# A change to a kernel

A Trainium2 kernel in raw Bass. Each change is traced through the code before it is run; then its result is given, and at the end why.

## The inputs

From the reference program:

~~~python
kernel_name = 'mk_decoder_preln_d1_seqx_r2_9cd521'
~~~

The reference program's inputs, by name, type and shape:

~~~text
x: float32 [2, 2048, 512]
ctx_1024: float32 [2, 77, 512]
mask_BxS2_ik0: int32 [2, 77]
L0_attn_Wq: float32 [1024, 512]
L0_attn_Wk: float32 [1024, 512]
L0_attn_Wv: float32 [1024, 512]
L0_attn_Wo: float32 [512, 1024]
L0_attn_rel_bias: float32 [32, 16]
L0_xattn_Wq: float32 [512, 512]
L0_xattn_bq: float32 [512]
L0_xattn_Wk: float32 [512, 512]
L0_xattn_bk: float32 [512]
L0_xattn_Wv: float32 [512, 512]
L0_xattn_bv: float32 [512]
L0_xattn_Wo: float32 [512, 512]
L0_xattn_bo: float32 [512]
L0_ffn_routing_token: float32 [512]
L0_ffn_gamma_light: float32 [512]
L0_ffn_w1_light: float32 [512, 256]
L0_ffn_b1_light: float32 [256]
L0_ffn_w2_light: float32 [256, 512]
L0_ffn_b2_light: float32 [512]
L0_ffn_gamma_heavy: float32 [512]
L0_ffn_w1_heavy: float32 [512, 2048]
L0_ffn_b1_heavy: float32 [2048]
L0_ffn_w2_heavy: float32 [2048, 512]
L0_ffn_b2_heavy: float32 [512]
~~~

## The kernel

This version passes the check below. Parts that the changes do not touch are left out, as marked.

~~~python
from contextlib import ExitStack
import concourse.bass as bass
from concourse import mybir
F32 = mybir.dt.float32
F32R = mybir.dt.float32r
I32 = mybir.dt.int32
U32 = mybir.dt.uint32
ALU = mybir.AluOpType
ACT = mybir.ActivationFunctionType
AX = mybir.AxisListType
P = 128
NB, S, D = 2, 2048, 512
H, DK = 16, 64
INNER = H * DK
KT = D // P
NT = S // P
BUCKETS, MAX_DIST = 32, 128
EPS = 1e-5
NH = NB * H
QW = 1024
QBLK = S // QW
# ... lines 22 to 24 left out
NEAR = 3 * P
# ... lines 26 to 28 left out
BLOCKS = S // 512
LOOKBACK = 2 * P
def near_columns(step):
    qb, kt = divmod(step, NT)
    first = (kt - 1) * P
    a = max(first, qb * QW, 0)
    b = min(first + NEAR, (qb + 1) * QW)
    return (a - qb * QW, b - qb * QW, a - first) if a < b else None
def segments(step):
    qb, kt = divmod(step, NT)
    near = near_columns(step)
    if near is None:
        return [(0, QW, "after" if kt * P < qb * QW else "before")]
    a, b, _ = near
    parts = [(0, a, "before"), (b, QW, "after"), (a, b, "near")]
    return [p for p in parts if p[0] < p[1]]
NEAR_STEPS = [s for s in range(STEPS) if near_columns(s)]
N_NEAR = len(NEAR_STEPS)
PROJ_GROUPS = {4 * tb + 1 + i: (tb, i) for tb in range(BLOCKS) for i in range(3)}
# ... lines 48 to 58 stand in the diff
        return 0, NT - 1 - LAST_MAX + g
    return 1, g - FIRST_MAX
def attention(nc, io, scr):
    with ExitStack() as c:
        def sb(name, shape, dt=F32):
            return c.enter_context(nc.sbuf_tensor(name, shape, dt))
# ... lines 65 to 67 left out
        xn_lo = sb("xn_lo", [P, KT, S], F32R)
        stacks = sb("stacks", [P, 2, 4, S], F32R)
        QA, KA, QB, KX = range(4)
        first_keys = sb("first_keys", [P, 2, LOOKBACK], F32R)
# ... lines 72 to 78 stand in the diff
        near_bias = sb("near_bias", [P, 2, NEAR])
        near_s = sb("near_s", [P, 2, NEAR])
        far_bias = sb("far_bias", [P, 2, 4])
# ... lines 82 to 85 left out
        sums = sb("sums", [P, 512])
        stats = sb("stats", [P, 2, 6])
        moments = sb("moments", [P, 2, 2])
        rstd = sb("rstd", [P, 2, 2])
        expo = sb("expo", [P, 1])
        ident = sb("ident", [P, P])
# ... lines 92 to 99 stand in the diff
        x_in = c_q[:, 0:2 * D].rearrange("p (a d) -> p a d", d=D)
        xn = c_q[:, 2 * D:4 * D].rearrange("p (a d) -> p a d", d=D)
        v_out = c_k[:, :].rearrange("p (a n) -> p a n", n=INNER)
        bucket = c_d[0:BUCKETS, 0:RT]
        rtab = c_d[0:H, RT:2 * RT]
        wv_in = probs[:, :, :].rearrange("p a (b n) -> p (a b) n", n=1024)
        wv_hi = stacks[:, 1, 0:2, :].rearrange("p a (b n) -> p (a b) n", n=1024)
        wv_lo = stacks[:, 0, 0:2, :].rearrange("p a (b n) -> p (a b) n", n=1024)
        ps = c.enter_context(nc.psum_tensor("ps", [P, 8, 512], F32))
        SC, PV, PB, MX = 0, 4, 5, 6
# ... lines 110 to 117 stand in the diff
        s["xn_stored"] = tuple(sem(f"a_xn_stored_{q}") for q in range(NT // 4))
        s["xn_ready"] = tuple(sem(f"a_xn_ready_{q}") for q in range(BLOCKS))
        block = c.enter_context(nc.Block())
        x_rows = io["x"].rearrange("b (t p) d -> (b t) p d", p=P)
        scr_v = scr["v"].rearrange("b h p t e -> (b h) p t e")
        scr_ctx = scr["ctx"].rearrange("b h e s -> (b h) e s")
        def past(engine, name, value):
            if not isinstance(value, int) or value > 0:
                engine.wait_ge(name, value)
        def heads(engine, head):
            head(-2, -1, 0)
            head(-1, -1, 1)
            head(0, 0, 0)
            with engine.Fori(0, NH // 2 - 2) as j:
                head(j * 2 + 1, j, 1)
                head(j * 2 + 2, j + 1, 0)
            for n in range(NH - 3, NH):
                head(n, n // 2, n % 2)
        def parts(n):
            inside = not isinstance(n, int)
            carry = inside or n > 0
            own = inside or n >= 0
            nxt = inside or -1 <= n < NH - 1
            prep = inside or n < NH - 2
            return carry, own, nxt, prep
        def has_max(n, g):
            _, own, nxt, _ = parts(n)
            return own if g <= LAST_MAX else nxt
        @block.gpsimd
        def _(pool):
            pool.memset(ones[:], 1.0)
            pool.memset(expo[:], -0.5)
            pool.memset(ident[:], 0.0).then_inc(s["zeros"], 1)
            for side in range(2):
                pool.memset(stacks[0:64, side, QB, :].bitcast(F32), 0.0)
                pool.memset(first_keys[0:64, side, :].bitcast(F32), 0.0).then_inc(s["zeros"], 1)
            pool.wait_ge(s["zeros"], 3)
# ... lines 155 to 163 left out
            def head(n, k, side):
                carry, own, nxt, prep = parts(n)
                if prep:
                    pool.wait_ge(s["w_hi"], n + 3)
                    pool.tensor_tensor(w_lo[:], w_in[:], w_hi[:].bitcast(F32), ALU.subtract).then_inc(s["w_split"], 1)
                if not own:
                    return
                for st in range(STEPS):
# ... lines 172 to 174 left out
                    pool.wait_ge(s["exped"], n * STEPS + st + 1)
                    pr = probs[:, st % PT_RING, :]
                    if kt == 1:
                        past(pool, s["sum_out"], 2 * n + qb - 1)
                        pool.tensor_tensor(acc[:, qb, :], probs[:, (st - 1) % PT_RING, :], pr, ALU.add).then_inc(s["summed"], 2)
                    else:
                        pool.wait_ge(s["summed"], n * STEPS + st)
                        pool.tensor_tensor(acc[:, qb, :], acc[:, qb, :], pr, ALU.add).then_inc(s["summed"], 1)
            heads(pool, head)
        @block.sync
        def _(sp):
# ... lines 186 to 190 left out
            for n in s["xn_stored"] + s["vstored"]:
                sp.sem_inc(n, 1)
            def store_rows(group):
                cols = slice(group * 512, (group + 1) * 512)
                sp.wait_ge(s["xlo"], group * 4 + 4)
                sp.dma_start(scr["xn"][0][:, :, cols], xn_hi[:, :, cols].bitcast(F32)).then_inc(s["xn_stored"][group], 16)
                sp.dma_start(scr["xn"][1][:, :, cols], xn_lo[:, :, cols].bitcast(F32)).then_inc(s["xn_stored"][group], 16)
# ... lines 198 to 208 left out
            sp.dma_start(scr["rtab"], rtab).then_inc(s["bias_stored"], 16)
            sp.dma_start(scr["rconst"], rconst[:]).then_inc(s["bias_stored"], 16)
            sp.wait_ge(s["bias_stored"], 32)
            sp.dma_start(scr["near"], bass.AP(scr["rtab_h"], P - 1, [[RT, H], [-1, P], [1, NEAR]])).then_inc(s["near_tab"], 16)
            norms(1, 0)
            sp.wait_ge(s["near_tab"], 16)
            for side in range(2):
                sp.wait_ge(s["vstored"][side], NB * 16 * NT // 2 + 1)
            for q in range(BLOCKS):
# ... lines 218 to 225 stand in the diff
                    cols = slice(tb * 512, (tb + 1) * 512)
                    sp.wait_ge(s["k_hi"], 4 * m + tb + 1)
                    sp.wait_ge(s["step_lo"], 4 * m + tb + 1)
                    sp.dma_start(stacks[:, side, KX, cols].bitcast(F32), c_k[:, cols]).then_inc(s["fill_max"], 16)
                    sp.dma_start(stacks[:, side, QA, cols].bitcast(F32), c_q[:, cols]).then_inc(s["fill_max"], 16)
                for tb in range(BLOCKS):
                    cols = slice(tb * 512, (tb + 1) * 512)
                    own = slice(LOOKBACK + tb * 512, LOOKBACK + (tb + 1) * 512)
                    for half in range(2):
# ... lines 235 to 240 stand in the diff
                    q0 = qb * QW + half * 512
                    sp.dma_start(scr_ctx[n, :, q0:q0 + 512], ctx_out[64 * half:64 * half + 64, :]).then_inc(s["ctx_stored"], 16)
            def xn_block(tb, reload):
                if reload:
                    cols = slice(tb * 512, (tb + 1) * 512)
                    sp.wait_ge(s["proj"], 4 * H - BLOCKS + tb + 1)
                    sp.dma_start(xn_hi[:, :, cols].bitcast(F32), scr["xn"][0][:, :, cols]).then_inc(s["xn_ready"][tb], 16)
                    sp.dma_start(xn_lo[:, :, cols].bitcast(F32), scr["xn"][1][:, :, cols]).then_inc(s["xn_ready"][tb], 16)
                else:
                    sp.sem_inc(s["xn_ready"][tb], 32)
            def head(n, side, h_next=None, h_weights=None, reload=False):
                carry, own, nxt, prep = parts(n)
                if nxt:
                    fill(n + 1, 1 - side)
                    past(sp, s["pved"], n * STEPS)
                    sp.dma_start(v_head[:, 1 - side, :, :], scr_v[n + 1]).then_inc(s["v_in"][1 - side], 16)
                    sp.dma_start(near_bias[:, 1 - side, :], scr["near"][h_next]).then_inc(s["near_in"][1 - side], 16)
                    sp.dma_start(far_bias[:, 1 - side, :], scr["rconst"][h_next].partition_broadcast(P)).then_inc(s["far_in"][1 - side], 16)
                if h_weights is not None:
                    sp.wait_ge(s["w_split"], n + 3)
                    sp.dma_start(w_in[:], io["wqk"][h_weights]).then_inc(s["w_in"], 16)
# ... lines 262 to 276 stand in the diff
            head(-2, 0, None, 1)
            head(-1, 1, 0, 2)
            head(0, 0, 1, 3)
            with sp.Fori(0, H // 2 - 2) as j:
# ... lines 281 to 283 left out
            head(H - 3, 1, H - 2, 0, reload=True)
            head(H - 2, 0, H - 1, 1)
            head(H - 1, 1, 0, 2)
            with sp.Fori(0, H // 2 - 2) as j:
                n = j * 2 + H
                head(n, 0, j * 2 + 1, j * 2 + 3)
                head(n + 1, 1, j * 2 + 2, j * 2 + 4)
            head(NH - 4, 0, H - 3, H - 1)
# ... lines 292 to 297 stand in the diff
        def _(pe):
            pe.wait_ge(s["consts_in"], 48)
            pe.matmul(ps[0:H, MX, :], rb_in[:], bucket, start=True, stop=True).then_inc(s["bias_mm"], 1)
# ... lines 301 to 304 left out
            with pe.Fori(0, NB) as b:
                def turn(t):
# ... lines 307 to 310 left out
                    for k in range(KT):
                        mm = pe.transpose(ps[:, t % 2, k * P:(k + 1) * P], xn[:, t % 2, k * P:(k + 1) * P], ident[:])
# ... lines 313 to 327 left out
                for t in range(NT + 1):
                    if t < NT:
                        turn(t)
                    if t >= 1:
# ... lines 332 to 347 stand in the diff
                for a in range(PIECE * piece, PIECE * (piece + 1)):
                    kk, wi, xi = TERMS[a]
                    mm = pe.matmul(ps[:, PB, :], w[wi][:, kk, :], xs[xi][:, kk, tb * 512:(tb + 1) * 512],
                                   start=a == 0, stop=a == len(TERMS) - 1)
                if piece == 2:
                    mm.then_inc(s["proj"], 1)
            def max_half(n, side, g, pair, i):
                late, qt = max_tile(g)
                m, mside = (n + 1, 1 - side) if late else (n, side)
                if i == 0:
                    if late and g == FIRST_MAX and pair == 0:
                        pe.wait_ge(s["fill_max"], FILLS_MAX * (m + 1))
                    past(pe, s["max_done"], NT * 2 * m + 2 * qt + pair)
# ... lines 361 to 363 left out
                if i == 1:
                    mm.then_inc(s["maxed"], 1)
            def score(side, st, half, kind):
# ... lines 367 to 375 left out
            def row_tiles(n, side, g, which, own, base):
# ... lines 377 to 381 left out
                if base and which == 1:
                    mm.then_inc(s["scored"], 1)
            def value(n, k, side, st):
# ... lines 385 to 387 left out
                if kt == 0:
                    past(pe, s["ctx_raw"], 2 * n + qb)
                for half in range(2):
                    mm = pe.matmul(ps[64 * half:64 * half + 64, PV, :], v_head[:, side, kt, :],
# ... lines 392 to 398 stand in the diff
            def head(n, k, side):
                carry, own, nxt, prep = parts(n)
                for g in range(GROUPS):
                    start = g % HALF_GROUPS == 0
                    if own:
                        past(pe, s["exped"], n * STEPS + 2 * g - 1)
                        if g == 0:
                            pe.wait_ge(s["fill_score"], FILLS_SCORE * (n + 1))
                        if start:
                            pe.wait_ge(s["neg_in"], 16 * (2 * n + g // HALF_GROUPS + 1))
                    row_tiles(n, side, g, 0, own, own and not start)
                    for which in range(2):
                        if not own:
                            continue
                        if which == 1:
                            past(pe, s["exped"], n * STEPS + 2 * g)
                        st = 2 * g + which
                        if start:
                            for half in range(2):
                                score(side, st, half, "first")
                        for half in range(2):
                            mm = score(side, st, half, "high")
                        if start or which == 0:
# ... lines 422 to 436 stand in the diff
                        value(n, k, side, 2 * g - 1)
                    elif carry and g == 0:
                        value(n - 1, None, 1 - side, STEPS - 2)
                        value(n - 1, None, 1 - side, STEPS - 1)
                    if g in SUM_GROUPS:
# ... lines 442 to 456 stand in the diff
            act.copy(rtab, ps[0:H, MX, :]).then_inc(s["bias_table"], 1)
            act.wait_ge(s["wv_in"], 16)
            act.copy(wv_hi, wv_in).then_inc(s["wv_hi"], 1)
            with act.Fori(0, NB) as b:
                def hi(t):
# ... lines 462 to 465 left out
                    act.copy(xn_hi[:, :, t * P:(t + 1) * P], ps[:, t % 2, :].rearrange("p (k n) -> p k n", k=KT)).then_inc(s["xhi"], 1)
                def vout(t):
                    g = b * NT + t
                    act.wait_ge(s["vstored"][t % 2], b * (8 * NT) + 16 * (t // 2) + 1)
                    for half in range(2):
                        act.wait_ge(s["vps"], 2 * g + half + 1)
                        act.copy(v_out[:, t % 2, half * 512:(half + 1) * 512], ps[:, 2 + (2 * t + half) % 4, :]).then_inc(s["vout"], 1)
                def store(t):
                    act.wait_ge(s["vout"], (b * NT + t) * 2 + 2)
                    act.dma_start(scr["v"][1 - b, :, :, t, :].rearrange("h p e -> p h e"),
# ... lines 476 to 480 left out
                        vout(t - 1)
                        store(t - 1)
            def split_w(m):
# ... lines 484 to 501 stand in the diff
                act.copy(sums[:], ps[:, PB, :]).then_inc(s["sum_out"], 1)
            def values_out(n, qb):
                act.wait_ge(s["pved"], n * STEPS + NT * (qb + 1))
                past(act, s["ctx_stored"], 32 * (2 * n + qb))
                act.copy(ctx_out[:], ps[:, PV, :]).then_inc(s["ctx_raw"], 1)
            def exp(n, k, side, st):
                act.wait_ge(s["scored"], n * STEPS + st + 1)
                if st == 0:
                    act.wait_ge(s["far_in"][side], k * 16 + 16)
                past(act, s["pved"], n * STEPS + st - PT_RING + 1)
                past(act, s["summed"], n * STEPS + st - PT_RING + 1)
                sc = ps[:, SC + 2 * (st % 2):SC + 2 * (st % 2) + 2, :].rearrange("p a n -> p (a n)")
                if st in NEAR_STEPS:
                    act.wait_ge(s["biased"], n * N_NEAR + NEAR_STEPS.index(st) + 1)
                for a, z, which in segments(st):
                    if which == "near":
                        ins = act.activation(probs[:, st % PT_RING, a:z], near_s[:, st % 2, 0:z - a], ACT.Exp)
                    else:
                        bias = {"before": far_bias[:, side, 1:2], "after": far_bias[:, side, 0:1]}[which]
                        ins = act.activation(probs[:, st % PT_RING, a:z], sc[:, a:z], ACT.Exp, bias=bias)
                ins.then_inc(s["exped"], 1)
# ... lines 523 to 534 stand in the diff
                            step_hi(n + 2, tb)
                        if tb == BLOCKS - 1 and nxt:
# ... lines 537 to 542 stand in the diff
                        values_out(n, 0)
                    if g in SUM_GROUPS:
                        qb = SUM_GROUPS[g]
                        if own if qb == 0 else carry:
                            sums_out(n if qb == 0 else n - 1, qb)
            heads(act, head)
            values_out(NH - 1, 1)
            sums_out(NH - 1, 1)
        @block.vector
        def _(dve):
# ... lines 553 to 557 left out
            dve.tensor_tensor(wv_lo, wv_in, wv_hi.bitcast(F32), ALU.subtract).then_inc(s["wv_lo"], 1)
            with dve.Fori(0, NB) as b:
                def stat(t):
# ... lines 561 to 564 left out
                    dve.sem_inc(s["held"], 1)
# ... lines 566 to 568 left out
                def norm(t):
# ... lines 570 to 573 left out
                    dve.tensor_scalar(xn[:, t % 2, :], x_in[:, t % 2, :], moments[:, t % 2, 0:1], rstd[:, t % 2, 1:2],
                                      ALU.subtract, ALU.mult).then_inc(s["xn"], 1)
                def lo(t):
                    g = b * NT + t
                    dve.wait_ge(s["xhi"], g + 1)
                    dve.tensor_tensor(xn_lo[:, :, t * P:(t + 1) * P], ps[:, t % 2, :].rearrange("p (k n) -> p k n", k=KT),
                                      xn_hi[:, :, t * P:(t + 1) * P].bitcast(F32), ALU.subtract).then_inc(s["xlo"], 1)
# ... lines 581 to 590 left out
            dve.memset(c_d[64:128, 0:LOOKBACK], 0.0).then_inc(s["lead"], 1)
            dve.wait_ge(s["lead"], 1)
            def largest(n, side, g, pair):
# ... lines 594 to 596 left out
                dve.wait_ge(s["maxed"], at + 1)
                dve.tensor_reduce(maxes[:, qt, pair:pair + 1], ps[:, MX:MX + 2, :], AX.XY, ALU.max).then_inc(s["max_done"], 1)
            def guards(m, k, side, half):
                q = slice(half * 8, half * 8 + 8)
                dve.wait_ge(s["max_done"], NT * 2 * m + NT * (half + 1))
                dve.tensor_reduce(max_q[:, q], maxes[:, q, :], AX.X, ALU.max).then_inc(s["neg1"], 1)
# ... lines 603 to 612 stand in the diff
                a, z, j0 = near_columns(st)
                dve.wait_ge(s["scored"], n * STEPS + st + 1)
                if st == 0:
# ... lines 616 to 679 stand in the diff
    return [x for v in s.values() for x in (v if isinstance(v, tuple) else (v,))]
TB = 4
NTILES = NB * NT
# ... lines 683 to 690 left out
def middle(nc, io, scr, out):
    with ExitStack() as c:
        def sb(name, shape, dt=F32):
            return c.enter_context(nc.sbuf_tensor("m_" + name, shape, dt))
# ... lines 695 to 713 left out
        ctx = sb("ctx", [P, 2, INNER // P, P])
# ... lines 715 to 733 left out
        ident = sb("ident", [P, P])
        ps = c.enter_context(nc.psum_tensor("m_ps", [P, 8, 512], F32))
# ... lines 736 to 766 left out
        def _(sp):
# ... lines 768 to 770 left out
            sp.dma_start(mask_i[:], io["mask"].partition_broadcast(P)).then_inc(s["weights_kv"], 16)
            sp.dma_start(bv[:], io["bv"].partition_broadcast(CL)).then_inc(s["weights_kv"], 16)
            for t in range(2):
                sp.dma_start(ctx[:, t, :, :], scr_ctx[0, t]).then_inc(s["ctx_in"][t], 16)
# ... lines 775 to 777 left out
            for dst, name in ROWS_1:
                sp.dma_start(dst[:], io[name].partition_broadcast(P)).then_inc(s["weights_1"], 16)
            for dst, name in LOADS_2:
                sp.dma_start(dst[:], io[name]).then_inc(s["weights_2"], 16)
            for dst, name in ROWS_2:
                sp.dma_start(dst[:], io[name].partition_broadcast(P)).then_inc(s["weights_2"], 16)
            def iteration(j, a, here, last=False):
                side = a % 2
                if here(0) and not last:
                    sp.wait_ge(s["ctx_lo"], j + 1)
                    sp.dma_start(ctx[:, side, :, :], scr_ctx[(j + 2) // NT, (j + 2) % NT]).then_inc(s["ctx_in"][side], 16)
                if here(2):
                    sp.wait_ge(s["r3"], j - 1)
                    sp.dma_start(scr_r3[j - 2], r3[:, side, :]).then_inc(s["r3_stored"][side], 16)
                    if a == 1:
                        sp.dma_start(scr["s"][(j - 5) // TB], sdot[:]).then_inc(s["s_stored"], 16)
# ... lines 794 to 811 left out
        def _(pool):
            pool.memset(expo[:], -0.5)
            pool.memset(k2[:], 0.0).then_inc(s["zero"], 1)
            pool.memset(ident[:], 0.0).then_inc(s["zero"], 1)
# ... lines 816 to 827 left out
            def iteration(j, a, here):
                if here(0):
                    pool.wait_ge(s["ctx_hi"], j + 1)
                    pool.tensor_tensor(ctx_lo[:, a % 2, :, :], ctx[:, a % 2, :, :], ctx_hi[:, a % 2, :, :].bitcast(F32), ALU.subtract).then_inc(s["ctx_lo"], 1)
                if a == 2 and here(2):
                    pool.wait_ge(s["v2"], NB)
                    if known(j - 2):
                        pool.wait_ge(s["o2mm"], j - 2)
                        pool.sem_inc(s["held_pool"], 1)
# ... lines 837 to 967 left out
        def _(act):
# ... lines 969 to 978 left out
            act.copy(wo_hi[:], wo[:]).then_inc(s["wo_hi"], 1)
            def iteration(j, a, here):
                if here(0):
# ... lines 982 to 984 left out
                    act.copy(ctx_hi[:, a % 2, :, :], ctx[:, a % 2, :, :]).then_inc(s["ctx_hi"], 1)
                if here(2):
                    for m in range(CM):
# ... lines 988 to 990 left out
                        act.copy(pt[:, HPT * m:HPT * (m + 1), :], ps[0:CL, TP + m % 2, :].rearrange("p (k n) -> p k n", n=P)).then_inc(s["pt"], 1)
# ... lines 992 to 1030 left out
        def _(dve):
# ... lines 1032 to 1044 left out
                dve.sem_inc(s["held"], 1)
# ... lines 1046 to 1048 left out
            def iteration(j, a, here):
# ... lines 1050 to 1077 left out
                if here(2):
# ... lines 1079 to 1103 left out
                    dve.tensor_scalar(r3[:, a % 2, :], xn3[:, a % 2, :], sq[:, 1:2], float(D) ** 0.5, ALU.mult, ALU.mult).then_inc(s["r3"], 1)
# ... lines 1105 to 1121 left out
def routed(nc, io, scr, out, index):
    with ExitStack() as c:
        def sb(name, shape, dt=F32):
            return c.enter_context(nc.sbuf_tensor("r_" + name, shape, dt))
# ... lines 1126 to 1143 left out
        rows = sb("rows", [P, S])
# ... lines 1145 to 1147 left out
        own = sb("own", [P, P])
        edge_own, edge = sb("edge_own", [P, NB]), sb("edge", [P, NB])
        over, tie, pick = (sb(n, [P, NB, NT]) for n in ("over", "tie", "pick"))
        run, place, zeros = (sb(n, [P, NB, NT]) for n in ("run", "place", "zeros"))
# ... lines 1152 to 1160 left out
        ident, ones = sb("ident", [P, P]), sb("ones", [P, P])
        ps = c.enter_context(nc.psum_tensor("r_ps", [P, 8, 512], F32))
# ... lines 1163 to 1172 left out
        def spread(ap):
            return ap.unsqueeze(2).to_broadcast([P, NB, NT])
        @block.sync
        def _(sp):
            for b in range(NB):
                sp.dma_start(s_max[:, b, 0:NT].rearrange("p (q t) -> p q t", t=TB),
                             scr["s"].rearrange("(b q) p t -> b p q t", b=NB)[b]).then_inc(s["s_in"], 16)
            for dst, name in LOADS:
                sp.dma_start(dst[:], io[name]).then_inc(s["weights"], 16)
            for dst, name in ROWS:
                sp.dma_start(dst[:], io[name].partition_broadcast(P)).then_inc(s["weights"], 16)
        @block.gpsimd
        def _(pool):
            pool.memset(ones[:], 1.0)
            pool.memset(zeros[:], 0.0)
            pool.memset(ident[:], 0.0).then_inc(s["zero"], 1)
# ... lines 1189 to 1193 left out
            for b in range(NB):
                pool.wait_ge(s["index"], b + 1)
                for t in range(HT):
                    pool.indirect_dma_start(r3[:, b, t, :], None, scr["r3"], bass.IndirectOffsetOnAxis(index[b][t][:, 0:1], 0)).then_inc(s["gathered"][b], 16)
# ... lines 1198 to 1205 left out
        def _(pe):
# ... lines 1207 to 1218 left out
            for lv in range(LEVELS):
                pe.wait_ge(s["en"], lv + 1)
                pe.matmul(ps[:, 0, 0:1], own[:], enough[:], start=True, stop=True).then_inc(s["en_mm"], 1)
# ... lines 1222 to 1269 left out
        def _(act):
# ... lines 1271 to 1280 left out
            act.copy(rows[:], ps[:, 4:8, :].rearrange("p a n -> p (a n)")).then_inc(s["bcr"], 1)
            act.wait_ge(s["weights"], N_LOADS)
            for b in range(NB):
                for t in range(HT):
                    act.wait_ge(s["tr"], HT * b + t + 1)
                    act.copy(turned[:, :, t * P:(t + 1) * P], ps[:, t % 2, :].rearrange("p (k n) -> p k n", k=KT)).then_inc(s["trt"], 1)
# ... lines 1287 to 1290 left out
        def _(dve):
# ... lines 1292 to 1301 left out
            with dve.Fori(0, N_ITERS // UNROLL) as r:
                for i in (r * UNROLL + u for u in range(UNROLL)):
                    dve.tensor_tensor(low[:], s_max[:], neg_a[:].unsqueeze(2).to_broadcast([P, NB, NT + 1]), ALU.min).then_inc(s["low"], 1)
                    dve.wait_ge(s["low"], i + 1)
                    dve.tensor_tensor(dif[:], low[:, :, 0:NT], spread(low[:, :, NT]), ALU.subtract).then_inc(s["dif"], 1)
# ... lines 1307 to 1309 left out
                    dve.scalar_tensor_tensor(neg_a[:], logs[:], ROUTE_EPS, low[:, :, NT], ALU.mult, ALU.add).then_inc(s["neg_a"], 1)
                    dve.wait_ge(s["neg_a"], i + 1)
                dve.sem_inc(s["m3"], 1)
            dve.tensor_tensor(low[:, :, 0:NT], s_max[:, :, 0:NT], spread(neg_a[:]), ALU.subtract).then_inc(s["kept"], 1)
# ... lines 1314 to 1319 left out
            dve.tensor_tensor(score[:], ex[:], kept[:], ALU.mult).then_inc(s["score"], 1)
            dve.wait_ge(s["score"], 1)
            dve.tensor_scalar(weight[:], score[:], -1.0, 1.0, ALU.mult, ALU.add).then_inc(s["w"], 1)
# ... lines 1323 to 1327 left out
            for lv in range(LEVELS):
# ... lines 1329 to 1338 left out
                dve.tensor_scalar(found[:], ps[:, 0, 0:1], 1.0, -1.0, ALU.mult, ALU.add).then_inc(s["f1"], 1)
# ... lines 1340 to 1344 left out
            for b in range(NB):
                first = slice(b * P // NB, b * P // NB + 1)
# ... lines 1347 to 1352 left out
            dve.tensor_tensor(tie[:], score[:], spread(edge[:]), ALU.is_equal).then_inc(s["over"], 1)
# ... lines 1354 to 1360 left out
            dve.tensor_tensor(place[:], run[:], tot(2), ALU.subtract).then_inc(s["r2"], 1)
# ... lines 1362 to 1364 left out
            dve.tensor_tensor(place[:], run[:], spread(need[:]), ALU.add).then_inc(s["r3s"], 1)
# ... lines 1366 to 1368 left out
            dve.tensor_tensor(place[:], run[:], tie[:], ALU.mult).then_inc(s["r3s"], 1)
# ... lines 1370 to 1377 left out
            dve.tensor_tensor(place[:], run[:], tot(4), ALU.subtract).then_inc(s["p1"], 1)
# ... lines 1379 to 1381 left out
            dve.tensor_tensor(place[:], run[:], pick[:], ALU.mult).then_inc(s["p2"], 1)
# ... lines 1383 to 1402 left out
            for b in range(NB):
                dve.wait_ge(s["y_in"][b], 16 * HT)
                for t in range(HT):
# ... lines 1406 to 1409 left out
                    dve.scalar_tensor_tensor(y[:, b, t, :], r3[:, b, t, :], picked[:, b, t, 1:2], y[:, b, t, :], ALU.mult, ALU.add).then_inc(s["y"], 1)
# ... lines 1411 to 1413 left out
def program(nc, io, out):
    scr = {}
    index = [[nc.alloc_sbuf_tensor(f"index{b}{t}", [P, 1], I32) for t in range(HT)] for b in range(NB)]
    rt = nc.dram_tensor("scr_rtab", (H, RT), F32, kind="Internal")
    scr["rtab_h"] = rt
    scr["rtab"] = rt.ap()
    scr["rconst"] = nc.dram_tensor("scr_rconst", (H, 4), F32, kind="Internal").ap()
    scr["near"] = nc.dram_tensor("scr_near", (H, P, NEAR), F32, kind="Internal").ap()
# ... lines 1422 to 1427 stand in the diff
    clear(nc, middle(nc, io, scr, out))
    routed(nc, io, scr, out, index)
def kernel(**inputs):
# ... lines 1431 to 1436 left out
    wq = a["L0_attn_Wq"].reshape(H, DK, KT, P)
    wk = a["L0_attn_Wk"].reshape(H, DK, KT, P)
# ... lines 1439 to 1481 left out
    half = BUCKETS // 2
# ... lines 1483 to 1488 left out
~~~

## The check

Each version is built for the chip and then run in the instruction-level simulator with its race detector on. The run must end, and the outputs must be finite and agree with the reference within bounds. A version can fail by a data race, a semaphore race, a deadlock, NaN or inf, wrong values, a read of memory that it has not written, or a refusal by the build. The simulator fills memory that was never written with NaN and refuses most reads of bytes that still belong to an earlier tile.

## Change 1, to the kernel above

~~~diff
--- before.py
+++ after.py
@@ -48,11 +48,10 @@
 EVAC_GROUPS = {4 * tb + 3: tb for tb in range(BLOCKS)}
 SPLIT_GROUPS = {4 * (tb + 1) % GROUPS: tb for tb in range(BLOCKS)}
 FIRST_MAX, LAST_MAX = 3, 2
-TURN_GROUPS = {12: 0, 4: 1}
 SUM_GROUPS = {12: 0, 4: 1}
-RECIP_GROUPS = {13: (0, 0), 14: (0, 2), 5: (1, 0), 6: (1, 2)}
-PIECES = 4
-PIECE_COLS = 512 // PIECES
+RECIP_GROUPS = {13: 0, 5: 1}
+CONTEXT_GROUPS = {14: 0, 6: 1}
+PART = 2 * 512 // P
 FILLS_MAX, FILLS_SCORE = 16 * 2 * BLOCKS, 16 * (3 * BLOCKS + 1)
 def max_tile(g):
     if g <= LAST_MAX:
@@ -72,7 +71,6 @@
         c_q = sb("c_q", [P, S])
         c_k = sb("c_k", [P, S])
         c_d = sb("c_d", [P, LOOKBACK + S])
-        dk = sb("dk", [64, 512])
         v_head = sb("v_head", [P, 2, NT, DK])
         probs = sb("probs", [P, PT_RING, QW])
         acc = sb("acc", [P, QBLK, QW])
@@ -92,8 +90,9 @@
         ones = sb("ones", [P, DK])
         maxes = sb("maxes", [P, NT, 2])
         max_q = sb("max_q", [P, NT])
-        neg_max = sb("neg_max", [P, NT])
-        neg_row = sb("neg_row", [NT // 2, 2, P], F32R)
+        neg_max = sb("neg_max", [P, NT], F32R)
+        part = sb("part", [P, PART])
+        part_inv = sb("part_inv", [P, PART])
         rb_in = sb("rb_in", [BUCKETS, H])
         rb_t = sb("rb_t", [H, BUCKETS])
         rconst = sb("rconst", [H, 4])
@@ -110,8 +109,9 @@
         names = """const_ready consts_in bias_table bias_mm bias_stored wv_in wv_hi wv_lo stat
             moment rstd1 rstd2 xn turned xhi xlo vps vout w_in w_hi w_split
             proj q_hi k_own k_hi q_lo step step_hi step_lo fill_max fill_score
-            maxed max_done neg1 turn_in turn_done neg_ready neg_in
-            scored biased exped summed pved summ sum_out recip ctx_raw ctx near_tab held ctx_stored zeros lead""".split()
+            maxed max_done neg1 neg_ready neg_stored neg_in
+            scored biased exped summed pved summ sum_out spread recip recip_stored recip_in
+            ctx_raw ctx near_tab held ctx_stored zeros lead""".split()
         s = {n: sem("a_" + n) for n in names}
         for n in ("x_in", "vstored", "v_in", "near_in", "far_in"):
             s[n] = (sem(f"a_{n}_0"), sem(f"a_{n}_1"))
@@ -218,8 +218,12 @@
                 sp.sem_inc(s["xn_ready"][q], 32)
             def guard(m, side, half):
                 sp.wait_ge(s["neg_ready"], 2 * m + half + 1)
+                sp.sem_inc(s["held"], 1)
+                past(sp, s["neg_in"], 16 * (2 * m + half))
+                sp.dma_start(scr["neg"][half].rearrange("(p t) -> p t", p=P), neg_max[:, half * 8:half * 8 + 8].bitcast(F32)).then_inc(s["neg_stored"], 16)
+                sp.wait_ge(s["neg_stored"], 32 * m + 16 * half + 16)
                 sp.dma_start(stacks[0:1, side, QB, half * QW:(half + 1) * QW].bitcast(F32).rearrange("o (t p) -> o t p", p=P),
-                             neg_row[:, half, :].bitcast(F32)).then_inc(s["neg_in"], 16)
+                             scr["neg"][half].rearrange("(o p t) -> o t p", o=1, p=P), allow_slow_non_contiguous=True).then_inc(s["neg_in"], 16)
             def fill(m, side):
                 past(sp, s["scored"], (m - 1) * STEPS)
                 for tb in range(BLOCKS):
@@ -235,6 +239,19 @@
                         sp.dma_start(stacks[64 * half:64 * half + 64, side, KA, cols].bitcast(F32), c_d[0:64, own]).then_inc(s["fill_score"], 16)
                     sp.dma_start(stacks[64:128, side, QB, cols].bitcast(F32), c_q[0:64, cols]).then_inc(s["fill_score"], 16)
                 sp.dma_start(first_keys[64:128, side, :].bitcast(F32), c_k[64:128, 0:LOOKBACK]).then_inc(s["fill_score"], 16)
+            def divisors(n, qb):
+                sp.wait_ge(s["sum_out"], 2 * n + qb + 1)
+                for half in range(2):
+                    rows = slice(64 * half, 64 * half + 64)
+                    sp.dma_start(part[rows, :], sums[64 * half:64 * half + 1, :].rearrange("o (p c) -> o p c", c=PART)).then_inc(s["spread"], 16)
+                sp.wait_ge(s["recip"], 2 * n + qb + 1)
+                sp.sem_inc(s["held"], 1)
+                past(sp, s["recip_in"], 64 * n + 32 * qb)
+                sp.dma_start(scr["inv"][qb].rearrange("(p c) -> p c", c=PART), part_inv[:]).then_inc(s["recip_stored"], 16)
+                sp.wait_ge(s["recip_stored"], 32 * n + 16 * qb + 16)
+                for half in range(2):
+                    sp.dma_start(sums[64 * half:64 * half + 64, :],
+                                 scr["inv"][qb, half * 512:(half + 1) * 512].partition_broadcast(64)).then_inc(s["recip_in"], 16)
             def store_ctx(n, qb):
                 sp.wait_ge(s["ctx"], 2 * n + qb + 1)
                 for half in range(2):
@@ -262,15 +279,17 @@
                     xn_block(0, reload)
                 if own:
                     guard(n, side, 1)
+                if carry:
+                    divisors(n - 1, 1)
+                    store_ctx(n - 1, 1)
                 if h_weights is not None:
                     xn_block(1, reload)
-                if carry:
-                    store_ctx(n - 1, 1)
+                if nxt:
+                    guard(n + 1, 1 - side, 0)
                 if h_weights is not None:
                     xn_block(2, reload)
-                if nxt:
-                    guard(n + 1, 1 - side, 0)
                 if own:
+                    divisors(n, 0)
                     store_ctx(n, 0)
                 if h_weights is not None:
                     xn_block(3, reload)
@@ -292,6 +311,7 @@
             head(NH - 3, 1, H - 2)
             head(NH - 2, 0, H - 1)
             head(NH - 1, 1)
+            divisors(NH - 1, 1)
             store_ctx(NH - 1, 1)
             sp.wait_ge(s["ctx_stored"], NH * QBLK * 32)
         @block.tensor
@@ -332,16 +352,11 @@
                         values(t - 1)
             def project(m, tb, piece):
                 if piece == 0:
-                    past(pe, s["k_hi"], 4 * m + tb)
-                    past(pe, s["step"], 4 * m + tb)
+                    past(pe, s["step_lo"], 4 * m + tb)
                     if tb == 1:
                         past(pe, s["sum_out"], 2 * (m - 2))
                     if tb == 3:
                         past(pe, s["sum_out"], 2 * (m - 2) + 1)
-                    if tb == 1:
-                        past(pe, s["neg_ready"], 2 * (m - 2) + 2)
-                    if tb == 3:
-                        past(pe, s["neg_ready"], 2 * (m - 1) + 1)
                     if tb == 0:
                         pe.wait_ge(s["w_split"], m + 1)
                     pe.wait_ge(s["xn_ready"][tb], (m + 1) * 32)
@@ -392,7 +407,9 @@
                                    probs[:, st % PT_RING, half * 512:(half + 1) * 512],
                                    start=kt == 0, stop=kt == NT - 1)
                 mm.then_inc(s["pved"], 1)
-            def sum_of(n, qb):
+            def sum_of(n, qb, stepped):
+                pe.wait_ge(s["step_lo"], stepped)
+                past(pe, s["sum_out"], 2 * n + qb)
                 pe.wait_ge(s["summed"], n * STEPS + NT * (qb + 1))
                 pe.matmul(ps[0:64, PB, :], ones[:], acc[:, qb, 0:512], start=True, stop=True)
                 pe.matmul(ps[64:128, PB, :], ones[:], acc[:, qb, 512:1024], start=True, stop=True).then_inc(s["summ"], 1)
@@ -422,15 +439,6 @@
                             mm.then_inc(s["scored"], 1)
                     if prep and g in PROJ_GROUPS:
                         project(n + 2, *PROJ_GROUPS[g])
-                    if g in TURN_GROUPS:
-                        half = TURN_GROUPS[g]
-                        if own if half else nxt:
-                            m = n if half else n + 1
-                            pe.wait_ge(s["turn_in"], 2 * m + half + 1)
-                            if prep:
-                                pe.wait_ge(s["k_hi"], 4 * (n + 2) + g // 4)
-                                pe.wait_ge(s["step"], 4 * (n + 2) + g // 4)
-                            pe.transpose(ps[0:NT // 2, PB, 0:P], neg_max[:, half * 8:half * 8 + 8], ident[:]).then_inc(s["turn_done"], 1)
                     row_tiles(n, side, g, 1, own, own and not start)
                     if own and g > 0:
                         value(n, k, side, 2 * g - 2)
@@ -442,15 +450,13 @@
                         qb = SUM_GROUPS[g]
                         of = n if qb == 0 else n - 1
                         if own if qb == 0 else carry:
-                            if qb == 1 or nxt:
-                                pe.wait_ge(s["neg_ready"], 2 * (n if qb else n + 1) + qb + 1)
-                            sum_of(of, qb)
+                            sum_of(of, qb, 4 * (n + 2) + g // 4 if prep else 4 * NH)
             pe.wait_ge(s["vout"], NB * 2 * NT)
             heads(pe, head)
             pe.wait_ge(s["exped"], NH * STEPS)
             for st in (STEPS - 2, STEPS - 1):
                 value(NH - 1, None, 1, st)
-            sum_of(NH - 1, 1)
+            sum_of(NH - 1, 1, 4 * NH)
         @block.scalar
         def _(act):
             act.wait_ge(s["bias_mm"], 1)
@@ -484,18 +490,19 @@
                 act.wait_ge(s["w_in"], 16 * (m + 1))
                 past(act, s["proj"], 4 * m)
                 act.copy(w_hi[:], w_in[:]).then_inc(s["w_hi"], 1)
-            def take_out(m, tb):
+            def queries_out(m, tb):
                 cols = slice(tb * 512, (tb + 1) * 512)
                 act.wait_ge(s["proj"], 4 * m + tb + 1)
                 if tb == 0:
                     past(act, s["fill_max"], FILLS_MAX * m)
                     past(act, s["fill_score"], FILLS_SCORE * m)
                 act.copy(c_q[0:64, cols].bitcast(F32R), ps[0:64, PB, :]).then_inc(s["q_hi"], 1)
+            def keys_out(m, tb):
                 act.copy(c_d[64:128, LOOKBACK + tb * 512:LOOKBACK + (tb + 1) * 512], ps[64:128, PB, :]).then_inc(s["k_own"], 1)
-                act.copy(c_k[0:64, cols].bitcast(F32R), ps[64:128, PB, :]).then_inc(s["k_hi"], 1)
+                act.copy(c_k[0:64, tb * 512:(tb + 1) * 512].bitcast(F32R), ps[64:128, PB, :]).then_inc(s["k_hi"], 1)
             def step_hi(m, tb):
                 act.wait_ge(s["step"], 4 * m + tb + 1)
-                act.copy(c_d[0:64, LOOKBACK + tb * 512:LOOKBACK + (tb + 1) * 512].bitcast(F32R), dk[:]).then_inc(s["step_hi"], 1)
+                act.copy(c_d[0:64, LOOKBACK + tb * 512:LOOKBACK + (tb + 1) * 512].bitcast(F32R), ps[0:64, PB, :]).then_inc(s["step_hi"], 1)
             def sums_out(n, qb):
                 act.wait_ge(s["summ"], 2 * n + qb + 1)
                 past(act, s["ctx"], 2 * n + qb)
@@ -523,12 +530,12 @@
             def head(n, k, side):
                 carry, own, nxt, prep = parts(n)
                 for g in range(GROUPS):
+                    if g == 0 and prep:
+                        split_w(n + 2)
                     if own:
                         exp(n, k, side, 2 * g)
-                    if g == 0 and prep:
-                        split_w(n + 2)
                     if prep and g in EVAC_GROUPS:
-                        take_out(n + 2, EVAC_GROUPS[g])
+                        queries_out(n + 2, EVAC_GROUPS[g])
                     if g in SPLIT_GROUPS:
                         tb = SPLIT_GROUPS[g]
                         if tb < BLOCKS - 1 and prep:
@@ -537,6 +544,8 @@
                             step_hi(n + 1, tb)
                     if own:
                         exp(n, k, side, 2 * g + 1)
+                    if prep and g in EVAC_GROUPS:
+                        keys_out(n + 2, EVAC_GROUPS[g])
                     if g == 0 and carry:
                         values_out(n - 1, 1)
                     if g == HALF_GROUPS and own:
@@ -603,10 +612,8 @@
                 dve.wait_ge(s["neg1"], 2 * m + half + 1)
                 if half == 0:
                     dve.wait_ge(s["far_in"][side], k * 16 + 16)
-                dve.tensor_scalar(neg_max[:, q], max_q[:, q], -1.0, far_bias[:, side, 2:3], ALU.mult, ALU.subtract).then_inc(s["turn_in"], 1)
-            def rows(m, half):
-                dve.wait_ge(s["turn_done"], 2 * m + half + 1)
-                dve.tensor_copy(neg_row[:, half, :], ps[0:NT // 2, PB, 0:P]).then_inc(s["neg_ready"], 1)
+                past(dve, s["neg_stored"], 16 * (2 * m + half - 1))
+                dve.tensor_scalar(neg_max[:, q], max_q[:, q], -1.0, far_bias[:, side, 2:3], ALU.mult, ALU.subtract).then_inc(s["neg_ready"], 1)
             def near(n, k, side, st):
                 if st not in NEAR_STEPS:
                     return
@@ -616,64 +623,62 @@
                     dve.wait_ge(s["near_in"][side], k * 16 + 16)
                 sc = ps[:, SC + 2 * (st % 2):SC + 2 * (st % 2) + 2, :].rearrange("p a n -> p (a n)")[:, a:z]
                 dve.tensor_tensor(near_s[:, st % 2, 0:z - a], sc, near_bias[:, side, j0:j0 + z - a], ALU.add).then_inc(s["biased"], 1)
-            def low_parts(m, tb):
+            def queries_low(m, tb):
                 cols = slice(tb * 512, (tb + 1) * 512)
                 dve.wait_ge(s["q_hi"], 4 * m + tb + 1)
                 dve.tensor_tensor(c_q[64:128, cols].bitcast(F32R), ps[0:64, PB, :], c_q[0:64, cols], ALU.subtract).then_inc(s["q_lo"], 1)
+            def step(m, tb):
                 dve.wait_ge(s["k_hi"], 4 * m + tb + 1)
-                past(dve, s["step_lo"], 4 * m + tb)
-                dve.tensor_tensor(dk[:], ps[64:128, PB, :], c_d[64:128, tb * 512:(tb + 1) * 512], ALU.subtract).then_inc(s["step"], 1)
+                dve.wait_ge(s["q_lo"], 4 * m + tb + 1)
+                dve.tensor_tensor(ps[0:64, PB, :], ps[64:128, PB, :], c_d[64:128, tb * 512:(tb + 1) * 512], ALU.subtract).then_inc(s["step"], 1)
             def step_lo(m, tb):
                 cols = slice(tb * 512, (tb + 1) * 512)
                 dve.wait_ge(s["step_hi"], 4 * m + tb + 1)
-                dve.tensor_tensor(c_k[64:128, cols].bitcast(F32R), dk[:], c_d[0:64, LOOKBACK + tb * 512:LOOKBACK + (tb + 1) * 512],
+                dve.tensor_tensor(c_k[64:128, cols].bitcast(F32R), ps[0:64, PB, :], c_d[0:64, LOOKBACK + tb * 512:LOOKBACK + (tb + 1) * 512],
                                   ALU.subtract).then_inc(s["step_lo"], 1)
-            def reciprocals(n, qb, first):
-                if first == 0:
-                    dve.wait_ge(s["sum_out"], 2 * n + qb + 1)
-                for piece in (first, first + 1):
-                    cols = slice(piece * PIECE_COLS, (piece + 1) * PIECE_COLS)
-                    dve.reciprocal(sums[:, cols], sums[:, cols]).then_inc(s["recip"], 1)
+            def reciprocals(n, qb):
+                dve.wait_ge(s["spread"], 64 * n + 32 * qb + 32)
+                past(dve, s["recip_stored"], 32 * n + 16 * qb)
+                dve.reciprocal(part_inv[:], part[:]).then_inc(s["recip"], 1)
             def context(n, qb):
-                dve.wait_ge(s["recip"], (n * QBLK + qb + 1) * PIECES)
+                dve.wait_ge(s["recip_in"], 64 * n + 32 * qb + 32)
                 dve.wait_ge(s["ctx_raw"], 2 * n + qb + 1)
                 dve.tensor_tensor(ctx_out[:], ctx_out[:], sums[:], ALU.mult).then_inc(s["ctx"], 1)
             def head(n, k, side):
                 carry, own, nxt, prep = parts(n)
                 for g in range(GROUPS):
+                    stepped = None
+                    if g in SPLIT_GROUPS:
+                        tb = SPLIT_GROUPS[g]
+                        if tb < BLOCKS - 1 and prep:
+                            stepped = (n + 2, tb)
+                        if tb == BLOCKS - 1 and nxt:
+                            stepped = (n + 1, tb)
                     if has_max(n, g):
                         largest(n, side, g, 0)
                     if own:
                         near(n, k, side, 2 * g)
-                    if g in TURN_GROUPS:
-                        half = TURN_GROUPS[g]
-                        if own if half else nxt:
-                            rows(n if half else n + 1, half)
-                    if prep and g in EVAC_GROUPS:
-                        low_parts(n + 2, EVAC_GROUPS[g])
+                    if stepped:
+                        step(*stepped)
                     if own:
                         near(n, k, side, 2 * g + 1)
                     if has_max(n, g):
                         largest(n, side, g, 1)
+                    if stepped:
+                        step_lo(*stepped)
+                    if prep and g in EVAC_GROUPS:
+                        queries_low(n + 2, EVAC_GROUPS[g])
                     if g == FIRST_MAX + NT // 2 - 1 and nxt:
                         guards(n + 1, k + side, 1 - side, 0)
                     if g == LAST_MAX and own:
                         guards(n, k, side, 1)
-                    if g in SPLIT_GROUPS:
-                        tb = SPLIT_GROUPS[g]
-                        if tb < BLOCKS - 1 and prep:
-                            step_lo(n + 2, tb)
-                        if tb == BLOCKS - 1 and nxt:
-                            step_lo(n + 1, tb)
-                    if g in RECIP_GROUPS:
-                        qb, first = RECIP_GROUPS[g]
-                        if own if qb == 0 else carry:
-                            reciprocals(n if qb == 0 else n - 1, qb, first)
-                            if first:
-                                context(n if qb == 0 else n - 1, qb)
+                    for groups, act_on in ((RECIP_GROUPS, reciprocals), (CONTEXT_GROUPS, context)):
+                        if g in groups:
+                            qb = groups[g]
+                            if own if qb == 0 else carry:
+                                act_on(n if qb == 0 else n - 1, qb)
             heads(dve, head)
-            for first in (0, 2):
-                reciprocals(NH - 1, 1, first)
+            reciprocals(NH - 1, 1)
             context(NH - 1, 1)
     return all_of(s)
 def all_of(s):
@@ -1422,6 +1427,8 @@
     scr["v"] = nc.dram_tensor("scr_v", (NB, H, P, NT, DK), F32, kind="Internal").ap()
     scr["xn"] = nc.dram_tensor("scr_xn", (2, P, KT, S), F32, kind="Internal").ap()
     scr["ctx"] = nc.dram_tensor("scr_ctx", (NB, H, DK, S), F32, kind="Internal").ap()
+    scr["inv"] = nc.dram_tensor("scr_inv", (QBLK, QW), F32, kind="Internal").ap()
+    scr["neg"] = nc.dram_tensor("scr_neg", (QBLK, QW), F32, kind="Internal").ap()
     clear(nc, attention(nc, io, scr))
     scr["r3"] = nc.dram_tensor("scr_r3", (NB * S, D), F32, kind="Internal").ap()
     scr["s"] = nc.dram_tensor("scr_s", (NBLK, P, TB), F32, kind="Internal").ap()
~~~

### Trace

1. The hunks, in order.
   - Constants: `TURN_GROUPS`, `PIECES` and `PIECE_COLS` go; `RECIP_GROUPS` becomes 13→0 and 5→1; `CONTEXT_GROUPS` is 14→0 and 6→1; PART = 8.
   - Buffers: `dk` and `neg_row` go; `neg_max` becomes F32R; `part` and `part_inv` [128, 8] arrive.
   - Semaphores: `turn_in`/`turn_done` out; `neg_stored`, `spread`, `recip_stored`, `recip_in` in.
   - SP: `guard` goes through `scr["neg"]`; `divisors` is new; the order in `head` changes.
   - PE: `project` and `sum_of` get new waits on bank PB; the transposes go.
   - ACT: `split_w` moves up, `take_out` is split, and `step_hi` reads PB.
   - DVE: `rows` goes; `step` writes `ps[0:64, PB]`; reciprocals and context are rearranged.
   - DRAM: `scr["inv"]` and `scr["neg"]`, each (2, 1024).

2. Space. Per partition, 2048 bytes of `dk` and 1024 of `neg_row` go, and 64 bytes arrive. SBUF use shrinks. The attention list holds about 73 semaphores, under the 256 on the core, of which some are reserved.

3. Bank PB over one head. The printed groups imply 16 per head: projections of tb at 4tb+1..4tb+3, evacuation at 3, 7, 11, 15, split at 4, 8, 12 and 0 of the next head, sums at 4 and 12. Can `step` overwrite queries still being read? `dve.wait_ge(s["q_lo"], 4 * m + tb + 1)` follows DVE's own read, itself behind `q_hi`, ACT's read. The wait on `k_hi` covers both ACT reads of the upper half. So `ps[0:64, PB]` is free when `step` writes it.

4. After `step`, ACT's `step_hi` waits `step`, and DVE's `step_lo` waits `step_hi`; the read-after-write on DVE is thus behind a semaphore. The next `project` waits `step_lo` at 4m+tb: for m=2, tb=1 that is 9, the tb=0 chain of m=2. With tb=0 it is 8, reached at group 0 of head 0. All PB readers precede that value. The concurrent ACT key copies and DVE query read touch partitions 64-127 and 0-63 respectively; the PSUM page allows different quadrants of one bank.

5. Sums in the same bank. `sum_of(of, qb, 4 * (n + 2) + g // 4 ...)` waits for 4(n+2)+1 at g=4 and 4(n+2)+3 at g=12: exactly tb 0 and tb 2 finished. The next projection, tb=1 or tb=3, waits `sum_out` 2n or 2n+1, which is the sum just taken. In heads NH-2 and NH-1 the value is 4·NH; the last `step_lo` (m = NH-1, tb=3) comes at group 0 of head NH-2, so it is reached.

6. Can that PE wait deadlock with DVE? At g=4 DVE runs a max, near(8), `step`, the second max, `step_lo`. PE issues both scores and `row_tiles(n, side, g, 1, ...)` before `sum_of`, so DVE's inputs exist. ACT's `step_hi` sits after exp(8), whose bias DVE makes before `step`; `k_hi` was given at group 3. No cycle is found.

7. SP order. `xn_block(1)` now follows `divisors(n - 1, 1)` and `store_ctx`, whose `ctx` comes at DVE group 6, yet PE projects tb=1 at group 5. Does PE wait on that block? `xn_ready` starts at 32 and head -2 adds 32, so head n brings it to 32(n+4), while projection m=n+2 needs 32(n+3). It was supplied one head earlier. In the reload head the `proj` waits fall at groups 3, 7, 11 and 15; other SP waits fall, among other groups, at 2, 5, 6, 10, 13 and 14. The printed order is chronological apart from `guard(n, side, 1)`, which is ready at group 2 but stands behind `xn_block(0)` at 3; PE needs its data only at group 8.

8. `guard`. For m=1, half=0: `neg_ready` 3, `neg_in` 32 (both earlier loads done), then the store, `neg_stored` 48, then the load. DVE rewrites those columns after `neg_stored` 16, the (0,0) store. Values 16(2m+half-1) count the store of (m-1, half). The scratch is written as p·8+t and read as t, p, so row position t·128+p gets query p of tile t, as the transpose gave. Shapes are [1, 8, 128] on both sides. The four-byte runs are slow and are declared so; 1024 descriptors are far below 65,535. `neg_max` is written by DVE as F32R, so the rounding is kept.

9. `divisors`. `sums` rows 0 and 64 hold the two halves of the sums, since every row of a `ones` matmul is equal. Each becomes 64×8 in `part`; all 128 rows are written before `part_inv` is computed, because DVE waits `spread` 64n+32qb+32, both transfers. SP waits `recip` before storing, waits `recip_stored` 32n+16qb+16 before reading back, and the broadcasts overwrite `sums` only after both spread reads. The past on `recip_stored` frees `part_inv`; the past on `recip_in` frees `scr["inv"]`. For n=0, qb=1: spread 64, recip 2, recip_in past 32, stored 32, recip_in 64. All agree.

10. `context` waits `recip_in` and `ctx_raw`; ACT's next `sums_out` waits `ctx` 2n+qb, so it does not overwrite inverses in use. `sum_out` for qb=0 is given at ACT group 12, and DVE asks at group 13; for qb=1, groups 4 and 5. The tail runs `divisors(NH - 1, 1)` between ACT's last `sums_out` and DVE's last two calls, with matching counts.

11. `held` is now raised by SP as well as DVE. DVE's printed increment lies in the normalisation, before any `neg_ready`, and SP's first printed increment follows a wait on `neg_ready`. They are ordered, and no printed wait uses it.

12. ACT's earlier `split_w(n + 2)` waits `w_in` 16(n+3), loaded in SP's head n-1, and `proj` 4(n+2), already waited for by the group 15 evacuation. Neither depends on exp(n, 0). `keys_out` comes after the `fill` waits in `queries_out`, so its targets are free.

13. Operand legality: `step` and `step_lo` each have one PSUM and one SBUF input, and PSUM is written as fp32, both allowed by the PSUM page. The transfers touch only SBUF and DRAM.

14. Forecast: no fault has been followed to its end. The riskiest new access is `step` writing `ps[0:64, PB]` in the shared bank; the waits on `q_lo` and on `step_lo` in `project` and `sum_of` close it. Some doubt remains over left-out lines and the builder's view of the strided reload.

Verdict before the run: it passes the check (chance of passing: 84 in 100).

### Result

The version passed the check. It also gave the right result on a Trainium2 chip.

## Why change 1 passed

A near version deadlocked:

~~~text
DeadlockException: Deadlock detected!
simulate(): machine quiescent with 27 timeline(s) still parked — deadlock:
  Core 0: PE waits for DVE, DVE waits for SP, SP waits for PE.
  The program has branches, so an instruction said to be still to come may never run.
  Core 0: PE is stuck at I-3616 (Matmult, kernel.py:375): a_max_done (Sem132) is 454 and must be >= 455. DVE I-7903 (TensorReduce, kernel.py:605) adds 1 on each pass of its loop, and DVE is stuck in that loop at I-12569; 133 more instructions would add to it.
  Core 0: DVE is stuck at I-12569 (FusedRegOps, just before kernel.py:640): a_spread (Sem144) is 800 and must be >= 832. SP I-1407 (DMACopy, kernel.py:246) would add 16, 
~~~

From that version to this one (the hunks that bear on the fault; 4 others are left out):

~~~diff
--- before.py
+++ after.py
@@ -278,13 +280,13 @@
                 if own:
                     guard(n, side, 1)
-                if h_weights is not None:
-                    xn_block(1, reload)
                 if carry:
                     divisors(n - 1, 1)
                     store_ctx(n - 1, 1)
                 if h_weights is not None:
-                    xn_block(2, reload)
+                    xn_block(1, reload)
                 if nxt:
                     guard(n + 1, 1 - side, 0)
+                if h_weights is not None:
+                    xn_block(2, reload)
                 if own:
                     divisors(n, 0)
~~~

The easiest place to break is the SP issue order in the reload head. SP works through its queue in order, so a wait in `xn_block` holds every later `divisors`.

The near version issued `xn_block(1, reload)` before `divisors(n - 1, 1)`. Its message fits head 13 (`H - 3`, the only call with `reload=True`):
- DVE needs `a_spread` 832 = 64·12 + 32 + 32, which is `reciprocals(12, 1)` at group 5. It has 800.
- PE needs `a_max_done` 455 = 32·14 + 2·3 + 1, tile 3 of head 14, at group 6. DVE supplies it only after group 5.
- SP's own stuck instruction is cut off in the message. Of the printed SP waits on PE before those spread transfers, the only one still unmet with PE at group 6 is the `proj` wait in `xn_block(1)`, 4·16 − 4 + 2 = 62, which PE raises at group 7.

So PE waits for DVE, DVE for SP, SP for PE, as printed.

Here `divisors(n - 1, 1)` and `store_ctx(n - 1, 1)` stand before `xn_block(1, reload)`. The spread transfers go out once `sum_out` comes at group 4, DVE passes group 5, PE reaches group 7, and the `proj` wait is met. Likewise `guard(n + 1, 1 - side, 0)`, ready at group 10, now precedes `xn_block(2, reload)`, which needs group 11; whether that second order alone would hang is not run.

The deciding rule comes from the code and the message: an in-order queue must not wait for a later group before serving an earlier one that the later group cannot be reached without.

The trace in hindsight. Step 7 decided it: it set the `proj` waits at groups 3, 7, 11 and 15 against other SP waits at 2, 5, 6, 10, 13 and 14, and found the order chronological but for `guard(n, side, 1)`. The near version's cycle is that order broken between 5 and 7.

Step 14 named `step` writing `ps[0:64, PB]` as the riskiest access, while the near version failed in the SP order of step 7.

The pass settles the doubt in step 14 about the builder and the strided reload, and the chip run was right too. Step 11 leaned on DVE lines partly left out.

To carry over. When transfers are added to an in-order DMA queue that also holds reloads waiting on a later group of the same loop, list the group at which each wait is met and check the queue order follows it, above all in the one iteration where the reload is real.
